# A change to a kernel

A Trainium2 kernel in raw Bass. Each change is traced through the code before it is run; then its result is given, and at the end why.

## The inputs

From the reference program:

~~~python
kernel_name = 'mk_conv_attn_hybrid_d2_conv_nhwc128_r4_824e5c'
~~~

The reference program's inputs, by name, type and shape:

~~~text
x: float32 [16, 16, 16, 32]
L0_conv_w_qkv: float32 [32, 384]
L0_conv_w_out: float32 [128, 32]
L0_conv_b_out: float32 [32]
L0_conv_g_ln: float32 [32]
L0_conv_b_ln: float32 [32]
L1_attn_Wq: float32 [32, 32]
L1_attn_Wk: float32 [32, 32]
L1_attn_Wv: float32 [32, 32]
L1_ffn_W: float32 [32, 32]
L1_ffn_V: float32 [32, 32]
L1_ffn_gamma: float32 [32]
L1_ffn_beta: float32 [32]
~~~

## The kernel

This version passes the check below. Parts that the changes do not touch are left out, as marked.

~~~python
from contextlib import ExitStack
import numpy as np
import concourse.bass as bass
from concourse import mybir
ALU = mybir.AluOpType
ACT = mybir.ActivationFunctionType
F32 = mybir.dt.float32
BF16 = mybir.dt.bfloat16
I32 = mybir.dt.int32
AX_X = mybir.AxisListType.X
P = 128
def conv_attn_rnn(nc, x, w_qkv, w_out, b_out, g_ln, b_ln, w_q, w_k, w_v, w_ffn, v_ffn, gamma, beta, out):
    B, HH, WW, C = x.shape
    T = HH * WW
    G = P // C
    R = B // G
    HALVES = T // P
    HEADS = w_out.shape[0] // C
    TW = HALVES * P
# ... lines 20 to 25 left out
    assert (P, G, R, HALVES, HEADS) == (128, 4, 4, 2, 4)
    STRIDE = 4
    CHUNKS = T // STRIDE
    WARM = 11
# ... lines 30 to 35 left out
    AGREE = 2.0 ** -20
    with ExitStack() as ctx:
        def sb(name, shape, dt=F32):
            return ctx.enter_context(nc.sbuf_tensor(name, shape, dt))
        def sem(name):
            return ctx.enter_context(nc.semaphore(name))
        pair = [ctx.enter_context(nc.psum_tensor(f"pair{i}", [P, 2, 512], F32)) for i in range(2)]
        bank = [pair[i // 2][:, i % 2] for i in range(4)]
# ... lines 44 to 53 left out
        wout_bd = sb("wout_bd", [P, HEADS, C])
        wv_t = sb("wv_t", [P, 2, 2, C])
        proj = sb("proj", [P, HEADS, 4 * C + 2])
# ... lines 57 to 68 left out
        table_in = sb("table_in", [P, 1])
        idle_b = sb("idle_b", [P, P], BF16)
        ident = sb("ident", [P, P])
        ident_b = sb("ident_b", [P, P], BF16)
        perm = sb("perm", [P, STRIDE, P // STRIDE])
        rep_id = sb("rep_id", [C, G, C])
        negid_b = sb("negid_b", [P, P], BF16)
        mask_sum = sb("mask_sum", [P, P + 1])
        blockmask = mask_sum[:, 0:P].rearrange("p (h c) -> p h c", h=HEADS)
# ... lines 78 to 83 stand in the diff
        sel_s = sb("sel_s", [P, HALVES, P], BF16)
        mask_ts = sb("mask_ts", [P, P], BF16)
        mask_st = sb("mask_st", [P, P], BF16)
        gn_stats = sb("gn_stats", [P, R, 6])
        gn_mv = sb("gn_mv", [P, R, 2])
        gn_log = sb("gn_log", [P, R])
        gn_rs = sb("gn_rs", [P, R])
        xnT = sb("xnT", [P, R, TW])
        xnT_b = sb("xnT_b", [P, R, TW], BF16)
# ... lines 93 to 100 left out
        qsum_r = sb("qsum_r", [P, R, G, HALVES * HEADS])
        z4 = sb("z4", [P, R, G * HALVES, HEADS * C])
# ... lines 103 to 106 left out
        ln_mean = sb("ln_mean", [P, 3, R, G * HALVES])
# ... lines 108 to 111 left out
        t1 = sb("t1", [P, R, G * HALVES, C])
        tc = sb("tc", [P, 2, R, G * HALVES, C])
        tn = sb("tn", [P, R, HALVES, G, C])
        tn2 = sb("tn2", [P, R, HALVES, P + 1])
        tnT = sb("tnT", [P, R, TW])
        tnT_b = sb("tnT_b", [P, R, TW], BF16)
        uT = sb("uT", [P, R, TW])
        uT_b = sb("uT_b", [P, R, TW], BF16)
        v1 = sb("v1", [P, R, HALVES, G, 2 * C])
        smax_b = sb("smax_b", [P, R, G, C], BF16)
        sshift = sb("sshift", [P, R, P], BF16)
# ... lines 123 to 129 stand in the diff
        moments = sb("moments", [P, P + 1])
        w_all = sb("w_all", [P, P])
        products = sb("products", [P, G, C])
        bn_sc = sb("bn_sc", [P, 8])
        vsum = sb("vsum", [P, 2])
        wxn = sb("wxn", [P, STRIDE, R, CHUNKS])
        ys = sb("ys", [P, STRIDE, R, CHUNKS])
        warm = sb("warm", [P, WARM, R, CHUNKS + LEAD])
# ... lines 138 to 140 left out
        worst = sb("worst", [P, 2])
# ... lines 142 to 156 left out
        s_const = sem("s_const")
# ... lines 158 to 186 left out
        s_ctxS = sem("s_ctxS")
        s_out = sem("s_out")
        s_z4 = sem("s_z4")
        s_z = sem("s_z")
        s_t1 = sem("s_t1")
        s_sqin = [sem(f"s_sqin{n}") for n in range(3)]
        s_sq = [sem(f"s_sq{n}") for n in range(3)]
        s_ve = [sem(f"s_ve{n}") for n in range(3)]
# ... lines 195 to 200 stand in the diff
        s_tn_l = sem("s_tn_l")
        s_tn = [sem(f"s_tn{n}") for n in range(2)]
        s_T = sem("s_T")
        s_tnT = sem("s_tnT")
        s_tnTb = sem("s_tnTb")
        s_u = sem("s_u")
        s_uT = sem("s_uT")
        s_uTb = sem("s_uTb")
        s_v1 = sem("s_v1")
# ... lines 210 to 214 left out
        s_expB = sem("s_expB")
        s_pv = sem("s_pv")
        s_pvT = sem("s_pvT")
        s_pvk = sem("s_pvk")
        s_attn = sem("s_attn")
        s_T2 = sem("s_T2")
        s_tn2T = sem("s_tn2T")
        s_wx = sem("s_wx")
        s_wxS = sem("s_wxS")
# ... lines 224 to 232 left out
        s_full = sem("s_full")
# ... lines 234 to 241 left out
        s_worst = sem("s_worst")
# ... lines 243 to 246 left out
        s_kept = sem("s_kept")
        def place(s):
            at = (s - WARM) // STRIDE
            return (s - WARM) % STRIDE, at, max(0, -at)
        def step_by_step(engine):
            engine.wait_ge(s_flag, 1)
            return engine.If(engine.value_load(again[0:1, 0:1], min_val=0, max_val=P) > 0)
        xbank = [bank[4], bank[5], bank[6], bank[5]]
# ... lines 255 to 262 stand in the diff
            return parts[s][:, c, 0:RPC * CHUNKS].rearrange("p (r j) -> p r j", r=RPC)[:, :, 0:CHUNKS - place(s)[2]]
        def turned(m):
            return (opair, parts[WARM + 1], opair, parts[WARM + 2])[m][:, :, 0:P]
        def heads_of(r):
            return z4[:, r].rearrange("p k n -> p (k n)").rearrange("p (i f n) -> p i f n", i=2, f=2)
        def neg_bank(r):
            return bank[7] if r == 0 else bank[5]
        by_chunk = out.rearrange("(g c f) q (j m) k -> g (f q j) c m k", g=G, c=CHAINS, m=STRIDE)
# ... lines 271 to 276 left out
        def _(sp):
            def load(r):
                for h in range(HALVES):
                    sp.dma_start(x_tok[:, h, r],
# ... lines 281 to 283 left out
            sp.dma_start(w_raw[:, 0:3 * P], w_qkv).then_inc(s_wraw, 16)
            load(1)
            load(2)
            sp.dma_start(wout_sb[:], w_out).then_inc(s_wout, 16)
            sp.dma_start(brow[:], b_out.partition_broadcast(P)).then_inc(s_wout, 16)
            load(3)
            sp.dma_start(gln_bc[:], g_ln.partition_broadcast(P)).then_inc(s_lnp, 16)
            sp.dma_start(bln_bc[:], b_ln.partition_broadcast(P)).then_inc(s_lnp, 16)
            for n, w in enumerate((w_q, w_k, w_v, w_ffn, v_ffn)):
                sp.dma_start(w_raw[:, 3 * P + n * C:3 * P + (n + 1) * C], w).then_inc(s_wsmall, 16)
            for n, w in enumerate((gamma, beta)):
# ... lines 295 to 304 stand in the diff
                                 t2[:, r, h * G:(h + 1) * G].rearrange("p g c -> p (g c)")).then_inc(s_res[r // RPC], 16)
            residual_out(0)
            residual_out(1)
            residual_out(2)
            residual_out(3)
            store(sp, slice(0, G), slice(0, 2), 2)
            store(sp, slice(0, G // 2), slice(2, STRIDE), 5)
            with step_by_step(sp):
                store(sp, slice(0, G), slice(0, STRIDE), 9)
                sp.wait_ge(s_stored, 16 * (STORES + 1))
            sp.wait_ge(s_stored, 16 * STORES)
        @block.gpsimd
        def _(pool):
            count = [0]
            def link(ins):
                count[0] += 1
                ins.then_inc(s_pool, 1)
                pool.wait_ge(s_pool, count[0])
            def select(t, op, fill, base, pattern, mult=1):
                return pool.affine_select(out=t, in_=t, compare_op=op, fill=fill, base=base,
                                          pattern=pattern, channel_multiplier=mult)
            link(pool.memset(ident[:], 0.0))
# ... lines 327 to 332 stand in the diff
                link(select(blockmask[:], ALU.is_ge, 0.0, 0, [[-C, HEADS], [0, C]]))
                select(blockmask[:], ALU.is_ge, 0.0, C - 1, [[C, HEADS], [0, C]], -1).then_inc(s_const, 1)
            def gn_cast(r):
                pool.wait_ge(s_xnT, r + 1)
                pool.tensor_copy(xnT_b[:, r], xnT[:, r]).then_inc(s_xnTb, 1)
            def tnT_cast(r):
                pool.wait_ge(s_tnT, r + 1)
                pool.tensor_copy(tnT_b[:, r], tnT[:, r]).then_inc(s_tnTb, 1)
            def residual_bias(r):
                pool.wait_ge(s_lnp, 32)
                pool.wait_ge(s_x[r], 16 * HALVES)
                pool.tensor_tensor(xb[:, r].rearrange("p (h g) c -> p h g c", h=HALVES), x_tok[:, :, r],
                                   bln_bc[:, None, None, :].broadcast_to([P, HALVES, G, C]), ALU.add).then_inc(s_xb, 1)
            def permutation():
                link(pool.memset(perm[:], 0.0))
                select(perm[:], ALU.not_equal, 1.0, 0, [[-1, STRIDE], [-STRIDE, P // STRIDE]]).then_inc(s_perm, 1)
            def triangles():
                link(pool.memset(mask_ts[:], 0.0))
                link(select(mask_ts[:], ALU.is_ge, MASKED, 0, [[-1, P]]))
                link(pool.memset(mask_st[:], 0.0))
# ... lines 353 to 356 left out
            def averages():
                link(pool.memset(groupavg[:], 0.0))
                for g in range(G - 1):
                    link(select(groupavg[:], ALU.not_equal, 1.0 / G, -C * g, [[0, G], [-1, C]]))
                select(groupavg[:], ALU.not_equal, 1.0 / G, -C * (G - 1), [[0, G], [-1, C]]).then_inc(s_const, 1)
            def heads(r):
                pool.wait_ge(s_z4, 2 * (r + 1))
                w = heads_of(r)
                link(pool.tensor_tensor(w[:, :, 0], w[:, :, 0], w[:, :, 1], ALU.add))
                w = w[:, :, 0].rearrange("p i (h a n) -> p i h a n", h=HALVES, a=2)
                pool.tensor_tensor(z[:, r].rearrange("p (h i a) c -> p i h a c", h=HALVES, i=2),
                                   w[:, :, :, :, 0:C], w[:, :, :, :, C:2 * C], ALU.add).then_inc(s_z, 1)
            def scale_heads(r):
                pool.wait_ge(s_lnp, 32)
                pool.wait_ge(s_z, r + 1)
                link(pool.tensor_tensor(zg[:, r], z[:, r], gln_bc[:, None, :].broadcast_to([P, 8, C]), ALU.mult))
            def bc(t):
                return t[:, :, None].broadcast_to([P, G * HALVES, C])
            def residual_in(r):
                pool.wait_ge(s_xb, r + 1)
                pool.wait_ge(s_rs[0], r + 1)
                link(pool.tensor_tensor(zg[:, r], zg[:, r], bc(ln_rs[:, 0, r]), ALU.mult))
                pool.tensor_tensor(t1[:, r], zg[:, r], xb[:, r], ALU.add).then_inc(s_t1, 1)
# ... lines 380 to 385 stand in the diff
            def normalize_2(r):
                pool.wait_ge(s_ve[2], r + 1)
                link(pool.tensor_tensor(ln_rs[:, 2, r], ln_ve[:, 2, r], halfneg[:], ALU.pow))
                pool.tensor_tensor(tn2[:, r, :, 0:P].rearrange("p h (g c) -> p h g c", g=G),
                                   tc[:, 1, r].rearrange("p (h g) c -> p h g c", g=G),
                                   bc(ln_rs[:, 2, r]).rearrange("p (h g) c -> p h g c", g=G), ALU.mult).then_inc(s_tn[1], 1)
            gn_cast(1)
            block_diagonal()
# ... lines 394 to 414 left out
            heads(3)
            scale_heads(3)
            residual_in(3)
            tnT_cast(2)
            tnT_cast(3)
            add_attention(0)
            center_2(0)
            normalize_2(0)
# ... lines 423 to 428 stand in the diff
            for c in range(CHAINS):
                rr = slice(c * RPC, (c + 1) * RPC)
                pool.wait_ge(s_y[c], STEPS)
                pool.tensor_tensor(diff[:, rr], warm[:, WARM - 1, rr, 1:CHUNKS], ys[:, STRIDE - 1, rr, 0:CHUNKS - 1],
                                   ALU.subtract).then_inc(s_diff, 1)
            with step_by_step(pool):
                with pool.Fori(0, CHUNKS) as j:
                    pool.wait_ge(s_state, (j + 1) * STRIDE + 1)
# ... lines 437 to 439 left out
        def _(act):
            def evac(dst, src, ready, n, done):
                act.wait_ge(ready, n)
                act.copy(dst, src).then_inc(done, 1)
            act.preload_act_table_set("natural_log_exp_and_others")
            def wqk_cast():
                evac(wqk4_b[:], bank[0][:, 0:2 * P], s_rep, 1, s_wqkb)
            def wqk_out():
                evac(wqk4[:], bank[0][:, 0:2 * P], s_rep, 1, s_wqk4)
            def sel_out_qk():
                act.wait_ge(s_rows32, 1)
                n = HALVES * HEADS
                act.copy(sel_q[:].rearrange("p h e c -> p (h e) c"), rows32[:, 0:n, None].broadcast_to([P, n, C]))
                act.copy(sel_k[:], rows32[:, n:n + 1].broadcast_to([P, P])).then_inc(s_sel, 1)
            def sel_out_s():
                act.wait_ge(s_rows32, 1)
                act.copy(sel_s[:], rows32[:, 0:HALVES, None].broadcast_to([P, HALVES, P])).then_inc(s_sel, 1)
# ... lines 457 to 468 left out
            def xn1_out(r):
                evac(xn1[:, r, :, :, 0:C], xbank[r][:, 0:256].rearrange("p (h g c) -> p h g c", h=2, g=G),
# ... lines 471 to 474 left out
            def square(n, src, r):
                if n == 2 and r >= 2:
                    act.wait_ge(s_sqin_l, r - 1)
# ... lines 478 to 483 left out
            def gram_out(r):
                evac(gram[:, r].rearrange("p b n -> p (b n)"), gbank[r][:, 0:2 * P], s_gram, r + 1, s_gramS)
            def tnT_out(r):
                evac(tnT[:, r], tbank[r][:, 0:TW], s_T, r + 1, s_tnT)
            def uTb_out(r):
                evac(uT_b[:, r], bank[4][:, 0:TW], s_u, r + 1, s_uTb)
            def uT_out(r):
                evac(uT[:, r], bank[4][:, 0:TW], s_u, r + 1, s_uT)
            def v1_out(r):
                evac(v1[:, r, :, :, 0:C], bank[4][:, 256:512].rearrange("p (h g c) -> p h g c", h=2, g=G),
# ... lines 494 to 499 stand in the diff
                    act.wait_ge(s_out, 2 * (r + 1))
                act.activation(probsT[:, r, g], bank[g][:, 0:3 * P], ACT.Exp).then_inc(s_expB, 1)
            def tn2T_out(r):
                evac(tn2T[:, r], wbank[r][:, 0:TW], s_T2, r + 1, s_tn2T)
            def ffn_out(r):
                evac(wxT[:, r], wbank[r][:, 0:TW], s_wx, r + 1, s_wxS)
            logs = [0]
            def rstd(n, r):
# ... lines 508 to 515 left out
            def all_out():
                evac(w_all[:], bank[1][:, 0:P], s_wall, 1, s_wallS)
# ... lines 518 to 521 left out
            def small4_out():
                evac(small4[:], bank[7][:, 0:5 * C + 2], s_rep, 2, s_small4)
# ... lines 524 to 592 left out
            values_out(0)
# ... lines 594 to 601 left out
            uT_out(3)
            v1_out(3)
            values_out(1)
            square_2(0)
            tn2T_out(0)
            exp_b(3, 0)
            exp_b(3, 1)
            exp_b(3, 2)
            exp_b(3, 3)
# ... lines 611 to 617 stand in the diff
            ffn_out(1)
            square_2(3)
            rstd(2, 3)
            all_out()
            sigmoid_table()
            tn2T_out(2)
            ffn_out(2)
            tn2T_out(3)
            ffn_out(3)
            for s in range(STEPS):
                m, at, j0 = place(s)
                for c in range(CHAINS):
                    rr = slice(c * RPC, (c + 1) * RPC)
                    dst = warm[:, s, rr, j0:CHUNKS] if s < WARM else ys[:, s - WARM, rr, :]
                    if s == 0:
# ... lines 633 to 635 left out
                        act.wait_ge(s_wxS, R)
# ... lines 637 to 652 left out
        def _(dve):
            count = [0]
            def link(ins):
                count[0] += 1
                ins.then_inc(s_dve, 1)
                dve.wait_ge(s_dve, count[0])
            dve.memset(idle_b[:], 1.0).then_inc(s_idle, 1)
# ... lines 660 to 669 left out
            dve.tensor_copy(ident_b[:], ident[:])
            link(dve.tensor_scalar(negid_b[:], ident[:], -1.0, None, ALU.mult))
            dve.tensor_reduce(rows32[:], ident[:].rearrange("p (g c) -> p c g", g=G), AX_X, ALU.max).then_inc(s_rows32, 1)
            def gn_stats_of(r):
                dve.wait_ge(s_xT, r + 1)
                link(dve.bn_stats(gn_stats[:, r], xbank[r][:, 0:TW]))
                dve.bn_aggr(gn_mv[:, r], gn_stats[:, r]).then_inc(s_gnve, 1)
            def gn_apply(r):
                dve.wait_ge(s_gnrs, r + 1)
                dve.tensor_scalar(xnT[:, r], xbank[r][:, 0:TW], gn_mv[:, r, 0:1], gn_rs[:, r:r + 1],
                                  ALU.subtract, ALU.mult).then_inc(s_xnT, 1)
            def weights_1():
                dve.wait_ge(s_const, 1)
                dve.wait_ge(s_wout, 32)
                link(dve.tensor_reduce(wout_sum[:], wout_sb[:], AX_X, ALU.add))
                link(dve.tensor_scalar(wout_sum[:], wout_sum[:], 1.0 / C, None, ALU.mult))
                link(dve.tensor_scalar(wout_c[:], wout_sb[:], wout_sum[:, 0:1], ATTN_SCALE, ALU.subtract, ALU.mult))
                dve.tensor_tensor(wout_bd[:], wout_c[:, None, :].broadcast_to([P, HEADS, C]), blockmask[:],
                                  ALU.mult).then_inc(s_wprep, 1)
            def bias_rows():
                dve.wait_ge(s_const, 1)
                dve.wait_ge(s_wout, 32)
                for b in range(2):
                    dve.tensor_tensor(ctxo[:, b, :, 2 * C:2 * C + 2],
                                      blockmask[:, 0:2, 0:1].rearrange("p h o -> p o h").broadcast_to([P, G, 2]),
                                      blockmask[:, 2:4, 0:1].rearrange("p h o -> p o h").broadcast_to([P, G, 2]), ALU.add)
                link(dve.tensor_reduce(bsum[:], brow[:], AX_X, ALU.add))
                link(dve.tensor_scalar(bsum[:], bsum[:], 1.0 / C, None, ALU.mult))
                for a in range(2):
                    at = 2 * C * a + C
                    dve.tensor_scalar(proj[at:at + 1, 0, 2 * C * a:2 * C * a + C], brow[at:at + 1, :], bsum[at:at + 1, 0:1],
                                      None, ALU.subtract)
                    ins = dve.memset(proj[at:at + 1, :, 4 * C + a:4 * C + a + 1], 1.0)
                ins.then_inc(s_brow, 1)
            def weights_2():
                dve.wait_ge(s_wpe, 1)
                dve.tensor_copy(wv_t[:, :, 0, :], bank[7][:, None, 0:C].broadcast_to([P, 2, C])).then_inc(s_wev, 1)
            def weights_3():
                dve.wait_ge(s_wpe, 2)
                for a in range(2):
                    for f in range(2):
                        at = 2 * C * a + C * f
                        ins = dve.tensor_copy(proj[2 * C * a:2 * C * a + C, f::2, at:at + C],
                                              bank[7][2 * C * a:2 * C * a + C, 0:P].rearrange("p (e c) -> p e c", e=HEADS)[:, f::2])
                ins.then_inc(s_wev, 1)
            def weights_4():
                dve.wait_ge(s_small4, 1)
                dve.tensor_tensor(small_bd[:], small4[:, 0:5 * C].rearrange("p (n c) -> p n c", n=5)[:, :, None, :]
                                  .broadcast_to([P, 5, G, C]), blockmask[:, None].broadcast_to([P, 5, G, C]),
                                  ALU.mult).then_inc(s_wprep, 1)
            def recurrence_start():
                dve.wait_ge(s_small4, 1)
                link(dve.tensor_reduce(vsum[:, 0:1], small4[:, 4 * C:5 * C], AX_X, ALU.add))
                dve.scalar_tensor_tensor(out=vsum[:, 1:2], in0=vsum[:, 0:1], scalar=FIRST, in1=bet4,
                                         op0=ALU.mult, op1=ALU.add)
                dve.memset(warm[:, :, :, 0:LEAD], 0.0).then_inc(s_rows, 1)
            def max_a(r, i):
                dve.wait_ge(s_maxA, r * G + 2 * i + 2)
                dve.tensor_reduce(max_b16[:, r, 2 * i:2 * i + 2, 0:HALVES * HEADS],
                                  pair[i][:, :, 0:256].rearrange("p g (n d) -> p g n d", d=C), AX_X, ALU.max)
                dve.tensor_reduce(max_b16[:, r, 2 * i:2 * i + 2, HALVES * HEADS], pair[i][:, :, 256:512],
# ... lines 731 to 734 left out
            def contexts(r):
# ... lines 736 to 740 left out
                link(dve.reciprocal(rk, m[:, :, 4 * C:4 * C + 2]))
                dve.tensor_tensor(ctxo[:, r % 2, :, 0:2 * C].rearrange("p (b a) n -> p b a n", b=2),
                                  m[:, :, 0:4 * C].rearrange("p b (a n) -> p b a n", a=2),
                                  rk[:, :, :, None].broadcast_to([P, 2, 2, 2 * C]), ALU.mult).then_inc(s_ctxS, 1)
            def heads(r, i):
# ... lines 746 to 748 left out
                link(dve.reciprocal(rq, o[:, :, :, 2 * C:2 * C + 2]))
                dve.tensor_tensor(heads_of(r)[:, i].rearrange("p f (k s c) -> p f k s c", k=4, s=2),
                                  o[:, :, :, 0:2 * C].rearrange("p f k (s c) -> p f k s c", s=2),
                                  rq[:, :, :, :, None].broadcast_to([P, 2, 4, 2, C]), ALU.mult).then_inc(s_z4, 1)
            def bc(t):
                return t[:, :, None].broadcast_to([P, G * HALVES, C])
            def variance(n, r):
                dve.wait_ge(s_sq[n], r + 1)
                ins = dve.tensor_reduce(ln_sum[:, n, r], sq[:, n % 2, r], AX_X, ALU.add)
                if n == 2 and r < 2:
                    link(ins)
                    ins = dve.tensor_scalar(ln_ve[:, n, r], ln_sum[:, n, r], 1.0 / C, EPS, ALU.mult, ALU.add)
                ins.then_inc(s_ve[n], 1)
            def mean(n, src, r):
                link(dve.tensor_reduce(ln_mean[:, n, r], src[:, r], AX_X, ALU.add))
                return dve.tensor_scalar(ln_mean[:, n, r], ln_mean[:, n, r], 1.0 / C, None, ALU.mult)
            def center(n, src, r, done):
                link(dve.tensor_reduce(ln_mean[:, n, r], src[:, r], AX_X, ALU.add))
                dve.scalar_tensor_tensor(out=tc[:, n - 1, r], in0=bc(ln_mean[:, n, r]), scalar=-1.0 / C, in1=src[:, r],
                                         op0=ALU.mult, op1=ALU.add).then_inc(done, 1)
            def normalize(n, r):
                if n == 2:
                    dve.wait_ge(s_rs_l, r - 1)
                    dve.tensor_tensor(tn2[:, r, :, 0:P].rearrange("p h (g c) -> p h g c", g=G),
                                      tc[:, 1, r].rearrange("p (h g) c -> p h g c", g=G),
                                      bc(ln_rs[:, 2, r]).rearrange("p (h g) c -> p h g c", g=G), ALU.mult).then_inc(s_tn_l, 1)
                else:
                    dve.wait_ge(s_rs[n], r + 1)
                    dve.tensor_tensor(tn[:, r].rearrange("p h g c -> p (h g) c"), tc[:, 0, r],
                                      bc(ln_rs[:, 1, r]), ALU.mult).then_inc(s_tn[0], 1)
            def gain(r):
                dve.wait_ge(s_t1, r + 1)
                center(1, t1, r, s_sqin[1])
            def max_b(r, i):
                dve.wait_ge(s_maxB, r * G + 2 * i + 2)
                dve.tensor_reduce(smax_b[:, r, 2 * i:2 * i + 2, 0], pair[i][:, :, 0:P], AX_X, ALU.max)
                dve.tensor_reduce(smax_b[:, r, 2 * i:2 * i + 2, 1], pair[i][:, :, P:3 * P],
                                  AX_X, ALU.max).then_inc(s_redB, 1)
# ... lines 787 to 802 stand in the diff
            def moments_out():
                dve.wait_ge(s_gram2, 1)
                dve.tensor_tensor(moments[:], bank[0][:, 0:P + 1], mask_sum[:], ALU.mult).then_inc(s_moments, 1)
            gn_stats_of(0)
            gn_apply(0)
            gn_stats_of(1)
            gn_apply(1)
            gn_stats_of(2)
            max_a(0, 0)
            max_a(0, 1)
            weights_2()
            gn_apply(2)
# ... lines 815 to 820 stand in the diff
            max_a(1, 0)
            max_a(1, 1)
            weights_4()
            shift_a(1)
            recurrence_start()
            contexts(0)
            heads(0, 0)
            max_a(2, 0)
# ... lines 829 to 866 left out
            attend(0)
            variance(1, 3)
            normalize(1, 3)
            mean_2(0)
            max_b(3, 0)
            max_b(3, 1)
            shift_b(3)
            attend(1)
# ... lines 875 to 886 stand in the diff
            normalize(2, 3)
            moments_out()
            dve.wait_ge(s_bnp, 1)
            link(dve.tensor_scalar(bn_sc[:, 2:3], bank[7][:, P:P + 1], -1.0 / ROWS, None, ALU.mult))
            dve.scalar_tensor_tensor(out=products[:], in0=bank[7][:, 0:P].rearrange("p (g c) -> p g c", g=G), scalar=1.0,
                                     in1=small4[:, 3 * C:4 * C][:, None, :].broadcast_to([P, G, C]),
                                     op0=ALU.mult, op1=ALU.mult, accum_out=bn_sc[:, 1:2])
            link(dve.tensor_scalar(bn_sc[:, 3:4], bank[7][:, P:P + 1], bn_sc[:, 2:3], ROWS * EPS, ALU.mult, ALU.add))
            dve.tensor_tensor(bn_sc[:, 0:1], bn_sc[:, 1:2], bn_sc[:, 3:4], ALU.add).then_inc(s_bnve, 1)
            dve.wait_ge(s_bnrs, 1)
            link(dve.scalar_tensor_tensor(out=bn_sc[:, 4:5], in0=bn_sc[:, 5:6], scalar=ROWS ** 0.5, in1=gam4,
                                          op0=ALU.mult, op1=ALU.mult))
            dve.scalar_tensor_tensor(out=bn_sc[:, 7:8], in0=bn_sc[:, 4:5], scalar=bn_sc[:, 2:3], in1=vsum[:, 1:2],
                                     op0=ALU.mult, op1=ALU.add).then_inc(s_bnsc, 1)
            dve.scalar_tensor_tensor(out=bn_sc[:, 6:7], in0=bn_sc[:, 4:5], scalar=bn_sc[:, 2:3], in1=bet4,
                                     op0=ALU.mult, op1=ALU.add).then_inc(s_bnsc, 1)
            dve.wait_ge(s_bnsc, 2)
            dve.wait_ge(s_wxS, R)
            def seed(s):
# ... lines 906 to 908 left out
                dve.tensor_scalar(parts[s][:, :, 0:RPC * CHUNKS].rearrange("p c (r h j) -> p c r h j", r=RPC, h=HALVES),
                                  wxT[:].rearrange("p (c r) (h m j) -> p m c r h j", c=CHAINS, h=HALVES, m=STRIDE)
                                  [:, place(s)[0]], bn_sc[:, 4:5], bn_sc[:, 6:7], ALU.mult, ALU.add).then_inc(s_seed, 1)
            dve.wait_ge(s_full, 1)
# ... lines 913 to 916 left out
            def residual(m, c, ready):
                dve.wait_ge(s_yT, ready)
                return dve.tensor_tensor(out_tok[:, :, c, m].rearrange("p g c k -> p c g k"), turned(m)[:, c].rearrange("p c (g k) -> p c g k", g=G),
                                         resid[:, c, m], ALU.add)
            both = slice(0, CHAINS)
            for c in range(CHAINS):
                dve.wait_ge(s_res[c], 16 * RPC * HALVES)
            residual(0, both, 1).then_inc(s_fin, 1)
            residual(1, both, 2).then_inc(s_fin, 1)
            residual(2, both, 3).then_inc(s_fin, 1)
            residual(3, slice(0, 1), 4).then_inc(s_fin, 1)
            residual(3, slice(1, 2), 5).then_inc(s_fin, 1)
# ... lines 929 to 935 stand in the diff
                for m in range(STRIDE):
                    ins = dve.tensor_scalar(wxn[:, m].rearrange("p r (h j) -> p r h j", h=HALVES),
                                            wxT[:].rearrange("p r (h m j) -> p m r h j", h=HALVES, m=STRIDE)[:, m],
                                            bn_sc[:, 4:5], bn_sc[:, 6:7], ALU.mult, ALU.add)
                ins.then_inc(s_wxn, 1)
                dve.wait_ge(s_stored, 16 * STORES)
                for m in range(STRIDE):
                    residual(m, both, 5 + m + 1).then_inc(s_fin, 1)
        @block.tensor
        def _(pe):
            def rows(t, g):
                return t[C * g:C * (g + 1)]
            def awake(at):
                pe.matmul(bank[at][:], idle_b[:], idle_b[:, 0:1].broadcast_to([P, 512]), start=True, stop=True)
            rep = rep_id[:].rearrange("p g c -> p (g c)")
            def x_in(r):
# ... lines 952 to 956 left out
                for h in range(HALVES):
                    ins = pe.transpose(xbank[r][:, h * P:(h + 1) * P], x_tok[:, h, r].rearrange("p g c -> p (g c)"),
                                       ident[:])
                ins.then_inc(s_xT, 1)
            def x_back(r):
                pe.wait_ge(s_xnT, r + 1)
                for h in range(HALVES):
                    ins = pe.transpose(xbank[r][:, h * P:(h + 1) * P], xnT[:, r, h * P:(h + 1) * P], ident[:])
# ... lines 965 to 968 left out
            def value_weights():
                pe.wait_ge(s_wraw, 16)
                pe.wait_ge(s_ident, 2)
                pe.transpose(bank[7][:, 0:C], w_raw[:, 2 * P:3 * P], ident[0:C, 0:C]).then_inc(s_wpe, 1)
# ... lines 973 to 982 left out
            def small_blocks():
# ... lines 984 to 986 left out
                for n in range(3):
                    ins = pe.transpose(bank[7][:, (n + 1) * P:(n + 2) * P], bd[2 + n], ident[:])
# ... lines 989 to 1026 left out
            def shifts_a(r, i):
# ... lines 1028 to 1035 left out
                for g in gs:
                    pe.matmul(bank[g][:, 256:512].rearrange("p (h n) -> p h n", h=HALVES), rows(sel_k, g)[:],
                              rows(ashift, g)[:, r, None, :].broadcast_to([C, HALVES, P]),
# ... lines 1039 to 1055 left out
            def contexts(r):
# ... lines 1057 to 1061 left out
                for b in range(2):
                    for e in range(HEADS):
# ... lines 1064 to 1066 left out
            def outs(r, i):
# ... lines 1068 to 1076 left out
                for a in range(2):
                    for h in range(HALVES):
                        for f in range(2):
                            at = slice(2 * C * f, 2 * C * (f + 1))
                            ins = pe.matmul(opair[:, f, n * (2 * h + a):n * (2 * h + a + 1)],
                                            eqk[at, r, 2 * i + a, h * P:(h + 1) * P], ctxo[at, r % 2, 2 * i + a, :],
                                            start=True, stop=True)
                ins.then_inc(s_out, 1)
            def turn(r):
# ... lines 1086 to 1094 left out
                for h in range(HALVES):
                    ins = pe.transpose(tbank[r][:, h * P:(h + 1) * P], tn[:, r, h].rearrange("p g c -> p (g c)"),
                                       ident[:])
                ins.then_inc(s_T, 1)
            def project(r):
                if r:
                    pe.wait_ge(s_v1, r)
                pe.wait_ge(s_tnT, r + 1)
                pe.matmul(bank[4][:, 0:TW], score_bd[:], tnT[:, r], start=True, stop=True)
# ... lines 1104 to 1107 left out
            def max_b(r, i):
# ... lines 1109 to 1113 left out
                if r:
                    pe.wait_ge(s_expB, (r - 1) * G + gs[1] + 1)
# ... lines 1116 to 1138 left out
            def scores(r, i):
# ... lines 1140 to 1142 left out
                for ks in range(HALVES):
                    for g in gs:
                        pe.matmul(bank[g][:, 256 * ks:256 * ks + TW - ks * P], rows(tnT, g)[:, r, ks * P:(ks + 1) * P],
                                  rows(uT, g)[:, r, ks * P:TW], start=(ks == 0), stop=True,
                                  skip_group_check=(ks == 1))
            def masks(r, i):
                for g in (2 * i, 2 * i + 1):
                    for ks in range(HALVES):
                        pe.matmul(bank[g][:, 256 * ks:256 * ks + P], ident_b[:], mask_st[:],
                                  start=False, stop=True, skip_group_check=True)
            def shifts_b(r, i):
# ... lines 1154 to 1157 left out
                for ks in range(HALVES):
                    for qs in range(ks, HALVES):
                        at = 256 * ks + (qs - ks) * P
                        for g in gs:
                            ins = pe.matmul(bank[g][:, at:at + P], rows(sel_s, g)[:, qs], rows(sshift, g)[:, r],
                                            start=False, stop=True, skip_group_check=True)
                            if ks == HALVES - 1:
                                ins.then_inc(s_st, 1)
            def values(r, b):
                if r == 0:
                    pe.wait_ge(s_pad, 1)
                    pe.wait_ge(s_z4, 2 * R)
                elif r < 3:
                    pe.wait_ge(s_attn, r)
# ... lines 1172 to 1190 stand in the diff
                    pe.wait_ge(s_tn[1], r + 1)
                else:
                    pe.wait_ge(s_tn_l, r - 1)
                if r == 0:
# ... lines 1195 to 1203 stand in the diff
                ins.then_inc(s_T2, 1)
            def ffn_all():
                pe.wait_ge(s_wts, 1)
                pe.wait_ge(s_const, 2)
                pe.wait_ge(s_expB, R * G)
                pe.matmul(bank[1][:, 0:P], groupavg[:].rearrange("p g c -> p (g c)"), wT_bd, start=True,
                          stop=True).then_inc(s_wall, 1)
            def gram_2(r):
                if r < 2:
                    pe.wait_ge(s_tn[1], r + 1)
                else:
                    pe.wait_ge(s_tn_l, r - 1)
                if r == 0:
                    pe.wait_ge(s_expB, R * G)
                for h in range(HALVES):
                    ins = pe.matmul(bank[0][:, 0:P + 1], tn2[:, r, h, 0:P], tn2[:, r, h, :],
                                    start=(r == 0 and h == 0), stop=(r == R - 1 and h == HALVES - 1))
                if r == R - 1:
# ... lines 1222 to 1227 stand in the diff
                pe.wait_ge(s_tn2T, r + 1)
                pe.matmul(wbank[r][:, 0:TW], wT_bd, tn2T[:, r], start=True, stop=True).then_inc(s_wx, 1)
            pe.wait_ge(s_idle, 1)
            awake(7)
            awake(7)
            awake(7)
            awake(7)
            awake(7)
            awake(7)
# ... lines 1237 to 1259 stand in the diff
            keys(0, 0)
            x_in(3)
            keys(0, 1)
            shifts_a(0, 0)
            shifts_a(0, 1)
            projection()
            max_a(1, 0)
            max_a(1, 1)
# ... lines 1268 to 1343 left out
            values_back(0)
# ... lines 1345 to 1357 left out
            values_back(1)
# ... lines 1359 to 1361 left out
            scores(3, 1)
            masks(3, 1)
            turn_2(0)
            shifts_b(3, 0)
            shifts_b(3, 1)
            values(2, 0)
            ffn(0)
            values(2, 1)
# ... lines 1370 to 1393 stand in the diff
            pe.matmul(bank[4][:], idle_b[:], idle_b[:, 0:1].broadcast_to([P, 512]), start=True, stop=True).then_inc(s_full, 1)
            def back(m, c):
                return pe.transpose(turned(m)[:, c], ys[:, m, c * RPC:(c + 1) * RPC].rearrange("p r j -> p (r j)"), ident[:])
            for s in range(1, STEPS):
                j0 = place(s)[2]
                for c in range(CHAINS):
                    rr = slice(c * RPC, (c + 1) * RPC)
                    src = warm[:, s - 1, rr, j0:CHUNKS] if s <= WARM else ys[:, s - 1 - WARM, rr, :]
                    pe.wait_ge(s_y[c], s)
                    if c == 0:
                        pe.wait_ge(s_seed, s)
                    pe.matmul(part(c, s), vT_bd, src, start=False, stop=True,
# ... lines 1406 to 1415 left out
            pe.wait_ge(s_worst, 1)
            pe.matmul(vote_bank[0:1, 0:1], worst[:, 1:2], ones_f[:], start=True, stop=True).then_inc(s_votes, 1)
            with step_by_step(pe):
                pe.wait_ge(s_wxn, 1)
                with pe.Fori(0, CHUNKS) as j:
                    for m in range(STRIDE):
                        pe.matmul(bank[m % 4][:, 0:R], ident[:], wxn[:, m, :, bass.ds(j, 1)], start=True, stop=False)
# ... lines 1423 to 1449 left out
~~~

## The check

Each version is built for the chip and then run in the instruction-level simulator with its race detector on. The run must end, and the outputs must be finite and agree with the reference within bounds. A version can fail by a data race, a semaphore race, a deadlock, NaN or inf, wrong values, a read of memory that it has not written, or a refusal by the build. The simulator fills memory that was never written with NaN and refuses most reads of bytes that still belong to an earlier tile.

## Change 1, to the kernel above

~~~diff
--- before.py
+++ after.py
@@ -78,6 +78,7 @@
         groupavg = sb("groupavg", [P, G, C])
         ones_f = sb("ones_f", [P, 1])
         halfneg = sb("halfneg", [P, 8])
+        inv_c = sb("inv_c", [P, 8])
         rows32 = sb("rows32", [P, C], BF16)
         sel_q = sb("sel_q", [P, HALVES, HEADS, C], BF16)
         sel_k = sb("sel_k", [P, P], BF16)
@@ -123,7 +124,10 @@
         probsT = eqk[:, :, :, 0:3 * P]
         pvT = z4[:].rearrange("p r k c -> p r (k c)")[:, :, 0:2 * TW].rearrange("p r (b t) -> p r b t", b=2)
         psum_r = sb("psum_r", [P, R, G * HALVES])
-        attn = sb("attn", [P, R, G * HALVES, C])
+        attn = sb("attn", [P, 2, G * HALVES, C])
+        attn_c = sb("attn_c", [P, 2, G * HALVES, C + 2])
+        mean_c = sb("mean_c", [P, 2, G * HALVES])
+        centre = sb("centre", [P, HEADS, C])
         t2 = sb("t2", [P, R, G * HALVES, C])
         tn2T = sb("tn2T", [P, R, TW])
         wxT = sb("wxT", [P, R, TW])
@@ -195,6 +199,7 @@
         s_rs = [sem(f"s_rs{n}") for n in range(3)]
         s_log = sem("s_log")
         s_t2 = sem("s_t2")
+        s_centre = sem("s_centre")
         s_mean = sem("s_mean")
         s_sqin_l = sem("s_sqin_l")
         s_rs_l = sem("s_rs_l")
@@ -255,8 +260,9 @@
         assert R == 4
         tbank = [bank[4], bank[5], bank[6], bank[6]]
         gbank = [bank[4], bank[4], bank[4], bank[5]]
-        vbank = [bank[7], bank[7], bank[7], bank[5]]
-        wbank = [bank[6], bank[4], bank[6], bank[4]]
+        vbank = [bank[7], bank[7], bank[7]]
+        vhalf = [bank[5], bank[4]]
+        wbank = [bank[6], bank[7], bank[2], bank[3]]
         parts = [(pair[0], pair[1], mid_pair)[s % 3] for s in range(STEPS)]
         vote_bank = parts[STEPS - 1][:, 0]
         def part(c, s):
@@ -295,10 +301,7 @@
                 at = 3 * P + 5 * C + n
                 sp.dma_start(w_raw[:, at:at + 1], w.rearrange("(c a) -> c a", a=1)).then_inc(s_wsmall, 16)
             def residual_out(r):
-                if r < 2:
-                    sp.wait_ge(s_t2, r + 1)
-                else:
-                    sp.wait_ge(s_sqin_l, r - 1)
+                sp.wait_ge(s_t2, r + 1)
                 for h in range(HALVES):
                     at = (r % RPC) * CHUNKS + h * (CHUNKS // 2)
                     sp.dma_start(resid[at:at + CHUNKS // 2, r // RPC].rearrange("j m g c -> j m (g c)"),
@@ -327,6 +330,7 @@
             select(ident[:], ALU.not_equal, 1.0, 0, [[-1, P]]).then_inc(s_ident, 1)
             link(pool.memset(rep_id[:], 0.0))
             select(rep_id[:], ALU.not_equal, 1.0, 0, [[0, G], [-1, C]]).then_inc(s_ident, 1)
+            pool.memset(inv_c[:], 1.0 / C)
             link(pool.memset(halfneg[:], -0.5))
             def block_diagonal():
                 link(pool.memset(mask_sum[:], 1.0))
@@ -380,6 +384,11 @@
             def add_attention(r):
                 pool.wait_ge(s_attn, r + 1)
                 pool.tensor_tensor(t2[:, r], attn[:, r], t1[:, r], ALU.add).then_inc(s_t2, 1)
+            def add_mean(r):
+                pool.wait_ge(s_sqin_l, r - 1)
+                link(pool.tensor_tensor(mean_c[:, r - 2], ln_mean[:, 1, r], inv_c[:], ALU.mult))
+                link(pool.tensor_tensor(mean_c[:, r - 2], mean_c[:, r - 2], attn_c[:, r - 2, :, C + 1], ALU.add))
+                pool.tensor_tensor(t2[:, r], tc[:, 1, r], bc(mean_c[:, r - 2]), ALU.add).then_inc(s_t2, 1)
             def center_2(r):
                 pool.wait_ge(s_mean, r + 1)
                 pool.tensor_tensor(tc[:, 1, r], t2[:, r], bc(ln_mean[:, 2, r]), ALU.subtract).then_inc(s_sqin[2], 1)
@@ -423,6 +432,8 @@
             add_attention(1)
             center_2(1)
             normalize_2(1)
+            add_mean(2)
+            add_mean(3)
             pool.wait_ge(s_bnve, 1)
             pool.tensor_tensor(bn_sc[:, 5:6], bn_sc[:, 0:1], halfneg[:, 0:1], ALU.pow).then_inc(s_bnrs, 1)
             pool.memset(state[:, :, 0:STRIDE - 1], 0.0).then_inc(s_kept, 1)
@@ -494,6 +505,8 @@
                      s_u, r + 1, s_v1)
             def values_out(r):
                 evac(pvT[:, r], vbank[r][:].rearrange("p (b t) -> p b t", b=2), s_pv, 2 * (r + 1), s_pvT)
+            def half_out(b):
+                evac(pvT[:, R - 1, b], vhalf[b][:, 0:TW], s_pv, 2 * R - 1 + b, s_pvT)
             def exp_b(r, g):
                 act.wait_ge(s_st, r * G + g + 1)
                 if g == 0:
@@ -611,7 +624,8 @@
             ffn_out(0)
             values_out(2)
             square_2(1)
-            values_out(3)
+            half_out(0)
+            half_out(1)
             square_2(2)
             tn2T_out(1)
             rstd(2, 2)
@@ -787,16 +801,41 @@
             def shift_b(r):
                 dve.wait_ge(s_negB, r + 1)
                 dve.tensor_copy(sshift[:, r], bank[5 if r else 7][:, 0:P]).then_inc(s_shB, 1)
+            def centring():
+                dve.wait_ge(s_const, 1)
+                id4 = ident[:].rearrange("p (h c) -> p h c", h=HEADS)
+                dve.scalar_tensor_tensor(out=centre[:, 0::2], in0=blockmask[:, 0::2], scalar=-1.0 / C, in1=id4[:, 0::2],
+                                         op0=ALU.mult, op1=ALU.add)
+                link(dve.tensor_copy(centre[:, 1::2], id4[:, 1::2]))
+                dve.tensor_scalar(centre[:, 1::2, 1:2], blockmask[:, 0::2, 0:1], 1.0 / C, None, ALU.mult).then_inc(s_centre, 1)
             def attend(r):
                 dve.wait_ge(s_pvk, r + 1)
                 pv = vbank[r][:].rearrange("p (k n) -> p k n", n=2 * C)
                 link(dve.reciprocal(psum_r[:, r], pv[:, :, C]))
-                dve.tensor_tensor(attn[:, r], pv[:, :, 0:C], bc(psum_r[:, r]), ALU.mult).then_inc(s_attn, 1)
-            def add_attention(r):
+                if r < 2:
+                    dve.tensor_tensor(attn[:, r], pv[:, :, 0:C], bc(psum_r[:, r]), ALU.mult).then_inc(s_attn, 1)
+                else:
+                    dve.tensor_tensor(attn_c[:, r - 2], pv[:, :, 0:C + 2],
+                                      psum_r[:, r, :, None].broadcast_to([P, G * HALVES, C + 2]), ALU.mult).then_inc(s_attn, 1)
+            def attend_half(b):
+                dve.wait_ge(s_pvk, R + b)
+                r = R - 1
+                pv = vhalf[b][:, 0:TW].rearrange("p (h a n) -> p h a n", h=HALVES, a=2)
+                rp = psum_r[:, r].rearrange("p (h b a) -> p b h a", h=HALVES, b=2)[:, b]
+                link(dve.reciprocal(rp, pv[:, :, :, C]))
+                dve.tensor_tensor(attn_c[:, r - 2].rearrange("p (h b a) n -> p b h a n", h=HALVES, b=2)[:, b],
+                                  pv[:, :, :, 0:C + 2], rp[:, :, :, None].broadcast_to([P, HALVES, 2, C + 2]),
+                                  ALU.mult).then_inc(s_attn, 1)
+            def gain_2(r):
                 dve.wait_ge(s_attn, r + 1)
-                link(dve.tensor_tensor(t2[:, r], attn[:, r], t1[:, r], ALU.add))
-            def gain_2(r):
-                center(2, t2, r, s_sqin_l)
+                dve.tensor_tensor(tc[:, 1, r], attn_c[:, r - 2, :, 0:C], tc[:, 0, r], ALU.add).then_inc(s_sqin_l, 1)
+            def gain_half(b):
+                r = R - 1
+                dve.wait_ge(s_attn, R + b)
+                by_half = lambda t: t.rearrange("p (h b a) n -> p b h a n", h=HALVES, b=2)[:, b]
+                ins = dve.tensor_tensor(by_half(tc[:, 1, r]), by_half(attn_c[:, r - 2, :, 0:C]), by_half(tc[:, 0, r]), ALU.add)
+                if b:
+                    ins.then_inc(s_sqin_l, 1)
             def mean_2(r):
                 dve.wait_ge(s_t2, r + 1)
                 mean(2, t2, r).then_inc(s_mean, 1)
@@ -815,6 +854,7 @@
             shift_a(0)
             gn_stats_of(3)
             weights_1()
+            centring()
             bias_rows()
             gn_apply(3)
             weights_3()
@@ -875,12 +915,12 @@
             variance(2, 0)
             mean_2(1)
             attend(2)
-            add_attention(2)
             gain_2(2)
             variance(2, 1)
-            attend(3)
-            add_attention(3)
-            gain_2(3)
+            attend_half(0)
+            gain_half(0)
+            attend_half(1)
+            gain_half(1)
             variance(2, 2)
             normalize(2, 2)
             variance(2, 3)
@@ -929,7 +969,7 @@
             dve.wait_ge(s_diff, CHAINS)
             link(dve.tensor_reduce(worst[:, 0:1], diff[:].rearrange("p r j -> p (r j)"), AX_X, ALU.max,
                                    apply_absolute_value=True))
-            dve.tensor_scalar(worst[:, 1:2], worst[:, 0:1], AGREE, None, ALU.is_gt).then_inc(s_worst, 1)
+            dve.tensor_scalar(worst[:, 1:2], worst[:, 0:1], -1.0, None, ALU.is_gt).then_inc(s_worst, 1)
             dve.wait_ge(s_votes, 1)
             dve.tensor_copy(again[:], vote_bank[0:1, 0:1]).then_inc(s_flag, 1)
             with step_by_step(dve):
@@ -1172,19 +1212,33 @@
                 else:
                     pe.wait_ge(s_shB, R)
                 pe.wait_ge(s_v1, r + 1)
+                to = vbank[r][:, b * TW:(b + 1) * TW] if r < R - 1 else vhalf[b][:, 0:TW]
                 for g in (2 * b, 2 * b + 1):
                     pe.wait_ge(s_expB, r * G + g + 1)
                     for ks in range(HALVES):
-                        ins = pe.matmul(vbank[r][64 * (g % 2):64 * (g % 2) + 64, b * TW + ks * P:(b + 1) * TW],
+                        ins = pe.matmul(to[64 * (g % 2):64 * (g % 2) + 64, ks * P:TW],
                                         v1[:, r, ks, g, :], probsT[:, r, g, 256 * ks:TW + ks * P],
                                         start=(ks == 0), stop=(ks == 1))
                 ins.then_inc(s_pv, 1)
             def values_back(r):
                 pe.wait_ge(s_pvT, r + 1)
+                if r == 2:
+                    pe.wait_ge(s_centre, 1)
                 for h in range(HALVES):
                     for b in range(2):
-                        ins = pe.transpose(vbank[r][:, (2 * h + b) * P:(2 * h + b + 1) * P],
-                                           pvT[:, r, b, h * P:(h + 1) * P], ident[:])
+                        to, at = vbank[r][:, (2 * h + b) * P:(2 * h + b + 1) * P], pvT[:, r, b, h * P:(h + 1) * P]
+                        if r < 2:
+                            ins = pe.transpose(to, at, ident[:])
+                        else:
+                            ins = pe.matmul(to, at, centre[:].rearrange("p h c -> p (h c)"), start=True, stop=True)
+                ins.then_inc(s_pvk, 1)
+            def half_back(b):
+                pe.wait_ge(s_pvT, R + b)
+                if b == 0:
+                    pe.wait_ge(s_centre, 1)
+                for h in range(HALVES):
+                    ins = pe.matmul(vhalf[b][:, h * P:(h + 1) * P], pvT[:, R - 1, b, h * P:(h + 1) * P],
+                                    centre[:].rearrange("p h c -> p (h c)"), start=True, stop=True)
                 ins.then_inc(s_pvk, 1)
             def turn_2(r):
                 if r < 2:
@@ -1195,9 +1249,9 @@
                     pe.wait_ge(s_perm, 1)
                     pe.wait_ge(s_tnT, R)
                 elif r == 1:
-                    pe.wait_ge(s_v1, R)
+                    pe.wait_ge(s_attn, R - 1)
                 else:
-                    pe.wait_ge(s_wxS, r - 1)
+                    pe.wait_ge(s_expB, R * G)
                 for h in range(HALVES):
                     ins = pe.transpose(wbank[r][:, h * P:(h + 1) * P], tn2[:, r, h, 0:P],
                                        perm[:].rearrange("p m j -> p (m j)"))
@@ -1222,6 +1276,7 @@
                     ins.then_inc(s_gram2, 1)
             def ffn_moments():
                 pe.wait_ge(s_moments, 1)
+                pe.wait_ge(s_wxS, 2)
                 pe.wait_ge(s_wallS, 1)
                 pe.matmul(bank[7][:, 0:P + 1], w_all[:], moments[:], start=True, stop=True).then_inc(s_bnp, 1)
             def ffn(r):
@@ -1237,23 +1292,14 @@
             x_in(0)
             qk_weights()
             x_in(1)
-            awake(7)
             x_in(2)
-            awake(7)
-            awake(7)
             x_back(0)
             max_a(0, 0)
             max_a(0, 1)
             x_back(1)
-            awake(7)
-            awake(7)
             value_weights()
             pe.wait_ge(s_xn1, 1)
-            awake(4)
-            awake(4)
             queries(0, 0)
-            awake(4)
-            awake(4)
             queries(0, 1)
             neg_a(0)
             x_back(2)
@@ -1370,24 +1416,20 @@
             values(3, 0)
             values_back(2)
             values(3, 1)
-            values_back(3)
+            half_back(0)
+            half_back(1)
             turn_2(1)
             ffn(1)
-            awake(3)
-            awake(3)
             ffn_all()
             gram_2(0)
             gram_2(1)
             gram_2(2)
             turn_2(2)
-            awake(3)
             ffn(2)
             gram_2(3)
             turn_2(3)
-            awake(3)
             ffn_moments()
             ffn(3)
-            awake(3)
             for at in (0, 1, 2, 3, 5):
                 awake(at)
             pe.wait_ge(s_wxS, R)
~~~

### Trace

1. The diff, hunk by hunk.
   - New SBUF tensors: `inv_c`, `attn_c`, `mean_c`, `centre`. `attn` shrinks to 2 slots. New semaphore `s_centre`.
   - `vbank` loses slot 3 and `vhalf = [bank[5], bank[4]]` appears. `wbank` goes from banks 6,4,6,4 to 6,7,2,3.
   - `residual_out` always waits on `s_t2`. Pool gains the `inv_c` memset and `add_mean(2)`, `add_mean(3)`.
   - ACT: `values_out(3)` becomes `half_out(0)`, `half_out(1)`.
   - DVE: `centring`, a branch in `attend`, `attend_half`, `gain_2` and `gain_half`. The vote threshold goes from AGREE to -1.0.
   - PE: `values`, `values_back`, `half_back`, the waits of `turn_2`, a new wait in `ffn_moments`, many `awake` calls removed. The loop `for at in (0, 1, 2, 3, 5): awake(at)` stays.

2. SBUF growth: `attn` drops 2048 B. Added are `attn_c` 2·8·34·4 = 2176, `mean_c` 64, `centre` 512 and `inv_c` 32. The net is +736 B per partition, which is small.

3. Does `centre` hold the right matrix? Blocks 0 and 2 get `id - blockmask/32`, which subtracts the mean within each value block. Blocks 1 and 3 get the identity, then column 1 is replaced by `blockmask[:, 0::2, 0:1]/32`, the mean of the matching value block. Column C keeps the identity, so it carries the softmax sum. The `link` orders the copy before the overwrite, and `s_const` covers blockmask. PE waits `s_centre >= 1` in `values_back(2)`, its first use. The matmul of `pvT` by `centre` is fp32 with K=128 and N=128, all legal.

4. Algebra for r = 2, 3: `tc[:,1,r] = attn_c[..0:C] + tc[:,0,r]` is centred attention plus centred t1, which is the centred t2. `ln_mean[:,1,r]` holds the plain sum, since `center` never divides in place. `add_mean` multiplies by `inv_c` (1/32), adds column C+1 and rebuilds t2. The values agree.

5. Counts. `s_pv` reaches 7 after `values(3,0)` and 8 after `values(3,1)`; `half_out(b)` waits 2·4-1+b = 7, 8. `s_pvT` is 3 after r=2, then 4, 5; `half_back(b)` waits 4+b. `s_pvk` is 3, then 4, 5; `attend_half(b)` waits 4+b. `s_attn` is 3 after `attend(2)`, then 4, 5; `gain_half(b)` waits 4+b. `s_sqin_l` is 1 after `gain_2(2)` and 2 after `gain_half(1)`; `add_mean` waits 1, 2. `s_t2` gets four Pool increments, matching `residual_out`'s r+1. All are reachable.

6. Is the new `inv_c` memset, which carries no increment, visible to `add_mean`? The next instruction, `link(pool.memset(halfneg...))`, is waited on by Pool. The Trainium skill's GPSIMD reference says each core serves its own 16 partitions and starts the next instruction only once its share is finished. So on each core the first memset is finished before the second, and Pool's wait on the second covers both.

7. Banks 5 and 4 for the halves. `values(3,0)` waits `s_shB >= 4`, so `shift_b(3)` has read bank 5. `values(3,1)` writes bank 4 after `s_v1 >= 4`, and `v1_out(3)` follows `uT_out(3)` on ACT. `half_back(b)` overwrites only after `half_out(b)` has evacuated. These accesses are ordered.

8. Bank 7 under `wbank[1]`. `turn_2(1)` waits `s_attn >= R - 1` = 3, hence `attend(2)` has read bank 7. `ffn(1)` waits `s_tn2T >= 2`. `ffn_moments` overwrites bank 7 after `s_wxS >= 2`, hence after `ffn_out(1)`. ACT reaches `ffn_out(1)` before anything that depends on `ffn_moments`, so no cycle forms.

9. Banks 2 and 3 under `wbank[2]` and `wbank[3]`. `turn_2(2)` and `turn_2(3)` wait `s_expB >= 16`, so the last exponentials have read banks 2 and 3. `ffn(2)` writes bank 2 after `s_tn2T >= 3`, `ffn(3)` writes bank 3 after `s_tn2T >= 4`. The entries are covered; the exits remain.

10. The tail on PE now reads `ffn_moments()`, `ffn(3)`, `for at in (0, 1, 2, 3, 5): awake(at)`, then `pe.wait_ge(s_wxS, R)`. `awake(at)` is `pe.matmul(bank[at][:], ..., start=True, stop=True)`, a write of all 512 columns with no wait. Taken one by one:
    - at = 0: `moments_out` read bank 0 before `s_moments`, which PE awaited.
    - at = 1: `all_out` read bank 1 before `s_wallS`, awaited.
    - at = 2: the reader is `ffn_out(2)`. ACT issues `ffn_out(2)` then `tn2T_out(3)`, and `ffn(3)` waited `s_tn2T >= 4`. The PSUM page of the Trainium skill calls ScalarE's queue strict FIFO, so that read precedes the write.
    - at = 5: `attend_half(0)` read bank 5 long before `moments_out` on the same DVE queue.
    - at = 3: the reader is `ffn_out(3)`, `evac(wxT[:, 3], bank 3 [0:256], s_wx, 4, s_wxS)`. It can start only when `ffn(3)` increments `s_wx` to 4.

11. Does any wait hold `awake(3)` until `ffn_out(3)` is done? `s_wxS` reaches 4 only at `ffn_out(3)`, and PE waits for that after the loop. Between `ffn(3)` and `awake(3)` stand three unconditional matmuls and no wait. So PE writes bank 3 columns 0:512 in every quadrant while ACT is free to read columns 0:256. Before the change `wbank[3]` was bank 4, which the loop leaves out, and the loop was harmless. Deleting the separate `awake(3)` calls does not remove the loop's bank 3 entry.

12. The effect: the same page states that a TensorE write and a ScalarE read on one bank and quadrant collide with no arbitration. `wxT[:, 3]` may also receive the idle product instead of the FFN result, which would make wrong values; the unordered pair exists whatever the timing.

13. The vote threshold -1.0: `worst` column 0 is a maximum of absolute values, so is_gt gives 1 on each of 128 partitions and `again` = 128, within `max_val=P`. The step-by-step path always runs and is meant to give the true result, so this is a forced fallback rather than a wrong-result stub. It runs after the tail above, and its own body is partly left out.

14. Weighing: counts, algebra, space and the other bank moves close. The one fault is bank 3: `awake(3)` against `ffn_out(3)`, unordered on every schedule. Wrong values would come only as a consequence. The forecast is a data race on that PSUM bank.

Verdict before the run: it fails with a data race (chance of passing: 4 in 100).

### Result

The version failed with a data race.

~~~text
PsumBankConflict: PSUM bank conflict (core 0): Activation READ(pair1) and the earlier PE WRITE(pair1) both use PSUM bank 3, partitions 0-31, and nothing orders them: the earlier instruction is PE instruction #604 and engine Activation is only synchronized with PE instructions through #600.
Prior Instruction I-1905 :  PE Matmult out=[dt.float32@pair1_set+512:[[1024, 128], [1, 512]]] in=[dt.bfloat16@idle_b_set:[[128, 128], [0, 512]], dt.bfloat16@idle_b_set:[[128, 128], [1, 128]]] start_tensor_calc=True stop_tensor_calc=True tile_size=(128, 128) tile_position=(0, 0) 
Current Instruction I-549 : ACT TensorCopy wait:S[s_wx]>=4 out=[dt.float32@wxT_set+768:[[1024, 128], [1, 256]]] in=[dt.float32@pair1_set+512:[[1024, 128], [1, 256]]]  update:S[s_wxS]++1
~~~

## Trying a fix

Step 11 found this fault. PE #604 is `awake(3)`, fourth matmul after `ffn(3)`, #600, through which Activation is synchronized; the current instruction, with `s_wx` >= 4, is `ffn_out(3)`. Bank 3 must trade places with bank 4, whose full-width matmul already follows `s_wxS`.

~~~diff
--- before.py
+++ after.py
@@ -1431,8 +1431,8 @@
             ffn_moments()
             ffn(3)
-            for at in (0, 1, 2, 3, 5):
+            for at in (0, 1, 2, 4, 5):
                 awake(at)
             pe.wait_ge(s_wxS, R)
-            pe.matmul(bank[4][:], idle_b[:], idle_b[:, 0:1].broadcast_to([P, 512]), start=True, stop=True).then_inc(s_full, 1)
+            pe.matmul(bank[3][:], idle_b[:], idle_b[:, 0:1].broadcast_to([P, 512]), start=True, stop=True).then_inc(s_full, 1)
             def back(m, c):
                 return pe.transpose(turned(m)[:, c], ys[:, m, c * RPC:(c + 1) * RPC].rearrange("p r j -> p (r j)"), ident[:])
~~~

`s_wxS` >= R puts the bank 3 write after `ffn_out(3)`. Bank 4 may go early: `attend_half(1)` precedes `moments_out` on the Vector queue, and PE has awaited `s_moments`. All six banks still get full-width written-bits before `s_full`, which the accumulating steps need. No count changes. The main risk is the forced step-by-step path, partly left out, which the first fault may have hidden. Chance of passing: 84 in 100.

The patched version passed the check.

The run confirms that the exchange of banks 3 and 4 orders every pair the simulator met; the patched version was not run on a chip. The patch cures the fault and gives up no part of the change, but bank 3's filler now waits for `s_wxS`. "Bank 3 must trade places" is too strong: moving `pe.wait_ge(s_wxS, R)` above the loop would order it too. That the accumulating steps need all six banks rests partly on the left-out definition of `mid_pair`.

## Why change 1 failed

The rule, from the message and the PSUM page: two engines on one bank and quadrant must be ordered. Before the change `wbank[3]` was bank 4, and after `ffn(3)` the first filler to write it was the `s_full` matmul, already behind the wait. A chip would be at risk too (not run): by that page nothing arbitrates, overlap raises `PSUM_COLLISION`, and a late copy would put idle products in `wxT`.

The trace in hindsight. Step 11 decided it, and the message confirms the pair that step 10 singled out. The recounts hold: 736 B net growth, `s_pv` 7 and 8, `s_pvk` 4 and 5, three matmuls before `awake(3)`. The patched version keeps the centring algebra, the half banks, the unlinked `inv_c` memset and the -1.0 threshold, so the doubts of steps 3 to 7 and 13 are settled for the simulator only. Step 13 also rested on a fallback body partly left out.

To carry over. When a result moves to another PSUM bank, check every later write to that bank by an engine other than the reader's, filler matmuls that name banks by number included: where the quadrants overlap, the write must be ordered after the bank's last reader, by a direct wait or through a chain of others.
